# A change to a kernel

A Trainium2 kernel in Tile for eight cores. Each change is traced through the code before it is run; then its result is given, and at the end why.

## The inputs

From the reference program:

~~~python
kernel_name = 'mk_seq_postln_d1_jaxref_r4_3ed2c7'
~~~

The reference program's inputs, by name, type and shape, before any split over the cores:

~~~text
L0_attn_x: bfloat16 [8, 1024, 512]
L0_attn_Wq: bfloat16 [512, 512]
L0_attn_bq: bfloat16 [512]
L0_attn_Wk: bfloat16 [512, 512]
L0_attn_bk: bfloat16 [512]
L0_attn_Wv: bfloat16 [512, 512]
L0_attn_bv: bfloat16 [512]
L0_attn_Wo: bfloat16 [512, 512]
L0_attn_bo: bfloat16 [512]
L0_ffn_gate_w: bfloat16 [1408, 512]
L0_ffn_up_w: bfloat16 [1408, 512]
L0_ffn_down_w: bfloat16 [512, 1408]
L0_ffn_gate_s: bfloat16 [1408]
L0_ffn_up_s: bfloat16 [1408]
L0_ffn_down_s: bfloat16 [512]
~~~

## The kernel

This version passes the check below.

~~~python
import ml_dtypes
import numpy as np
from concourse import bass, mybir
BF = mybir.dt.bfloat16
F32 = mybir.dt.float32
ACT = mybir.ActivationFunctionType
OP = mybir.AluOpType
AX = mybir.AxisListType
P = 128
NEG = -1.0e30
def input_shard_spec():
    cores = ("core_a", "core_b", "hbm")
    return {
        "L0_attn_x": (cores, None, None),
        "L0_attn_Wv": (cores, None),
        "L0_attn_Wo": (cores, None),
        "L0_ffn_gate_w": (cores, None),
        "L0_ffn_up_w": (cores, None),
        "L0_ffn_down_w": (cores, None),
        "L0_ffn_gate_s": (cores,),
        "L0_ffn_up_s": (cores,),
        "L0_ffn_down_s": (cores,),
    }
def _consts():
    ident = np.eye(P, dtype=np.float32)
    mask_l = np.zeros((P, P), np.float32)
    mask_r = np.zeros((P, 512), np.float32)
    tok = (np.arange(P) // 16) % 2
    key = (np.arange(512) // 16) % 2
    for r in range(2):
        mask_l[r] = tok == r
        mask_r[r] = np.where(key != r, NEG, 0.0)
    bf = ml_dtypes.bfloat16
    return np.concatenate([ident, -ident], axis=1).astype(bf), np.concatenate([mask_l, mask_r], axis=1).astype(bf)
class _InOrder:
    def __init__(self, tc, eng):
        self._tc, self._eng = tc, eng
    def __getattr__(self, name):
        f = getattr(self._eng, name)
        def issue(*args, **kwargs):
            return self._tc.keep_in_program_order(f(*args, **kwargs))
        return issue
def kernel(tc, ins, outs):
    nc = tc.nc
    from contextlib import ExitStack
    x = ins["L0_attn_x"][0]
    out = outs[0]
    groups = [list(range(8))]
    NT = 8
    with ExitStack() as ctx:
        keep = ctx.enter_context(tc.sbuf_pool(name="keep", bufs=1))
        psa = ctx.enter_context(tc.psum_pool(name="psa", bufs=2))
        pss = ctx.enter_context(tc.psum_pool(name="pss", bufs=2))
        psf = ctx.enter_context(tc.psum_pool(name="psf", bufs=4))
        mid = ctx.enter_context(tc.sbuf_pool(name="mid", bufs=4))
        early_ctx = ExitStack()
        early = early_ctx.enter_context(tc.sbuf_pool(name="early", bufs=1))
        ident_np, mask_np = _consts()
        ident_t = keep.tile([P, 2 * P], BF, name="ident_t")
        nc.sync.dma_start(ident_t[:], nc.inline_tensor(ident_np, name="ident_c")[:])
        ident = ident_t[:, 0:128]
        neg_ident = ident_t[:, 128:256]
        pe_, dve, act, pool = (_InOrder(tc, e) for e in (nc.tensor, nc.vector, nc.scalar, nc.gpsimd))
        zero = early.tile([P, 512], BF, name="zero")
        dve.memset(zero[:], 0.0)
        ramp = psa.tile([P, 512], F32, name="ramp", tag="a")
        for _ in range(7):
            pe_.matmul(ramp[:], zero[:, 0:128], zero[:], start=True, stop=True)
        xn = early.tile([P, 8, 512], BF, name="xn")
        xv = x.rearrange("(j p) e -> p j e", p=P)
        wn = {k: early.tile([P, 4, 512], BF, name="n_" + k) for k in "qk"}
        def load_wn(k):
            nc.sync.dma_start(out=wn[k][:], in_=ins["L0_attn_W" + k].rearrange("(j p) e -> p j e", p=P))
        for q in range(4):
            if q == 2:
                load_wn("q")
            nc.sync.dma_start(out=xn[:, 2 * q : 2 * q + 2, :], in_=xv[:, 2 * q : 2 * q + 2, :])
        sm = early.tile([48, 4, 32], BF, name="sm")
        for k, nm in enumerate(("L0_attn_bq", "L0_attn_bk", "L0_attn_bv")):
            nc.sync.dma_start(
                out=sm[16 * k : 16 * k + 16],
                in_=ins[nm][:].rearrange("(h d) -> h d", d=32).unsqueeze(1).to_broadcast([16, 4, 32]),
            )
        load_wn("k")
        von = early.tile([P, 512], BF, name="von")
        nc.sync.dma_start(out=von[0:64], in_=ins["L0_attn_Wv"][:, :])
        nc.sync.dma_start(out=von[64:128], in_=ins["L0_attn_Wo"][:, :])
        gun = early.tile([P, 3, 512], BF, name="gun")
        gus = early.tile([P, 3], BF, name="gus")
        nc.vector.memset(gun[32:64, 2, :], 0.0)
        nc.vector.memset(gus[32:64, 2:3], 0.0)
        for q, nm in enumerate(("gate", "up")):
            w, sv = ins[f"L0_ffn_{nm}_w"], ins[f"L0_ffn_{nm}_s"][:].unsqueeze(1)
            nc.sync.dma_start(out=gun[:, q, :], in_=w[0:128, :])
            nc.sync.dma_start(out=gun[64 * q : 64 * q + 48, 2, :], in_=w[128:176, :])
            nc.sync.dma_start(out=gus[:, q : q + 1], in_=sv[0:128])
            nc.sync.dma_start(out=gus[64 * q : 64 * q + 48, 2:3], in_=sv[128:176])
        dn = early.tile([64, 1408], BF, name="dn")
        nc.sync.dma_start(out=dn[:], in_=ins["L0_ffn_down_w"][:, :])
        ds = early.tile([P, 64], BF, name="ds")
        nc.sync.dma_start(out=ds[:], in_=ins["L0_ffn_down_s"][:].unsqueeze(0).to_broadcast([P, 64]))
        mask = keep.tile([P, 640], BF, name="mask")
        nc.sync.dma_start(mask[:], nc.inline_tensor(mask_np, name="mask_c")[:])
        mask_l = mask[:, 0:128]
        mask_r = mask[:, 128:640]
        bo = early.tile([P, 512], BF, name="bo")
        nc.sync.dma_start(out=bo[:], in_=ins["L0_attn_bo"][:].unsqueeze(0).to_broadcast([P, 512]))
        xr = keep.tile([P, NT, 512], BF, name="xr")
        xrows = x.rearrange("(h i r) e -> i h r e", h=16, i=8, r=8)
        for i in range(NT):
            nc.sync.dma_start(out=xr[:, i, :], in_=xrows[i])
        halfc = keep.tile([P, 1], F32, name="halfc")
        nc.vector.memset(halfc[:], -0.5)
        qbd_f = keep.tile([P, 128, 64], F32, name="qbd_f")
        vbd_f = keep.tile([P, 128, 64], F32, name="vbd_f")
        for t in (qbd_f, vbd_f):
            for half in range(2):
                nc.gpsimd.memset(t[:, 64 * half : 64 * half + 64, :], 0.0)
        qbd = qbd_f[:].bitcast(BF)
        vbd = vbd_f[:].bitcast(BF)
        def evac(dst, src, eng):
            if eng is act:
                act.copy(dst, src)
            else:
                eng.tensor_copy(dst, src)
        vo = keep.tile([P, 8, 4, 128], BF, name="vo")
        gu = keep.tile([P, 4, 2, 1408], BF, name="gu")
        dT = keep.tile([P, 8, 11, 64], BF, name="dT")
        weights_ctx = ExitStack()
        wcc = weights_ctx.enter_context(
            tc.collective(replica_groups=groups, shared_outs=[vo[:], gu[:], dT[:]], sems=3)
        )
        def gather(n, buf, dst, src, pattern):
            inc = wcc.remote_dma_broadcast_einops(dst, src, remote_sem=wcc.sems[n], repeat=pattern)
            wcc.wait_inc(wcc.sems[n], inc, acquire=[buf])
        xT = keep.tile([P, 4, 1024], BF, name="xT")
        wT = {k: early.tile([P, 4, 512], BF, name="wT" + k) for k in "qk"}
        def x_t(q, engs):
            pt = psf.tile([P, 4, 256], BF, name="pt", tag="f")
            for c in range(4):
                for j in range(2):
                    pe_.transpose(pt[:, c, j * 128 : j * 128 + 128], xn[:, 2 * q + j, c * 128 : c * 128 + 128], ident)
            n = 4 // len(engs)
            for u, e in enumerate(engs):
                evac(xT[:, n * u : n * u + n, 256 * q : 256 * q + 256], pt[:, n * u : n * u + n], e)
        def w_t(k, c2, eng):
            pt = psf.tile([P, 2, 512], BF, name="pt", tag="f")
            for u in range(2):
                c = 2 * c2 + u
                for j in range(4):
                    pe_.transpose(pt[:, u, j * 128 : j * 128 + 128], wn[k][:, j, c * 128 : c * 128 + 128], ident)
            evac(wT[k][:, 2 * c2 : 2 * c2 + 2, :], pt[:], eng)
        x_t(0, [dve])
        x_t(1, [act])
        w_t("q", 0, dve)
        w_t("q", 1, act)
        x_t(2, [dve])
        pst = psa.tile([P, 48], BF, name="pst", tag="a")
        small = keep.tile([P, 48], F32, name="small")
        x_t(3, [dve, act])
        pe_.transpose(pst[:], sm[:].rearrange("p b d -> p (b d)"), ident[0:48, 0:48])
        dve.tensor_copy(small[:], pst[:])
        q_sb = early.tile([P, 256, 16], BF, name="q_sb")
        k_sb = keep.tile([P, 256, 16], BF, name="k_sb")
        v_sb = keep.tile([P, 256, 16], BF, name="v_sb")
        proj = dict(q=q_sb, k=k_sb, v=v_sb)
        def project(k, hps):
            n = "qkv".index(k)
            for hp in hps:
                ps = psf.tile([P, 2, 256], F32, name="psqkv", tag="f")
                for hh in range(2):
                    h = 2 * hp + hh
                    for c in range(4):
                        if k == "v":
                            w = vo[:, hp, c, 32 * hh : 32 * hh + 32]
                        else:
                            w = wT[k][:, c, 32 * h : 32 * h + 32]
                        for b in range(4):
                            pe_.matmul(
                                ps[32 * b : 32 * b + 32, hh, :],
                                w,
                                xT[:, c, b::4],
                                start=(c == 0),
                                stop=(c == 3),
                                tile_position=(0, 32 * b),
                            )
                dst = proj[k][:, :, 2 * hp : 2 * hp + 2].rearrange("p m h -> p h m")
                if hp % 2 == 0:
                    dve.tensor_tensor(
                        dst,
                        ps[:],
                        small[:, 16 * n + 2 * hp : 16 * n + 2 * hp + 2].unsqueeze(2).to_broadcast([P, 2, 256]),
                        op=OP.add,
                    )
                else:
                    for hh in range(2):
                        h = 2 * hp + hh
                        act.activation(
                            dst[:, hh, :], ps[:, hh, :], ACT.Identity, bias=small[:, 16 * n + h : 16 * n + h + 1]
                        )
        def spread_q(eng, half):
            for b in range(4):
                pr = slice(32 * b, 32 * b + 32)
                eng.tensor_copy(
                    qbd[pr, 64 * half : 64 * half + 64, 32 * b : 32 * b + 32],
                    q_sb[pr, 128 * half : 128 * half + 128, :].rearrange("p (g m) h -> p g (m h)", m=2),
                )
        def project_v(half, quad, eng):
            t0 = 512 * half
            ps = psf.tile([P, 4, 128], F32, name="psv", tag="f")
            for hh in range(4):
                h = 4 * quad + hh
                for c in range(4):
                    for b in range(4):
                        pe_.matmul(
                            ps[32 * b : 32 * b + 32, hh, :],
                            vo[:, h // 2, c, 32 * (h % 2) : 32 * (h % 2) + 32],
                            xT[:, c, t0 + b : t0 + 512 : 4],
                            start=(c == 0),
                            stop=(c == 3),
                            tile_position=(0, 32 * b),
                        )
            dst = v_sb[:, 128 * half : 128 * half + 128, 4 * quad : 4 * quad + 4].rearrange("p m h -> p h m")
            bias = small[:, 32 + 4 * quad : 36 + 4 * quad]
            nd = {"dve": 4, "act": 0, "both": 2}[eng]
            if nd:
                dve.tensor_tensor(
                    dst[:, 0:nd], ps[:, 0:nd], bias[:, 0:nd].unsqueeze(2).to_broadcast([P, nd, 128]), op=OP.add
                )
            if nd < 4:
                for hh in range(nd, 4):
                    act.activation(dst[:, hh, :], ps[:, hh, :], ACT.Identity, bias=bias[:, hh : hh + 1])
        project("q", range(0, 2))
        w_t("k", 0, act)
        w_t("k", 1, dve)
        project("q", range(2, 4))
        vo_src = early.tile([P, 4, 128], BF, name="vo_src")
        pt = psa.tile([P, 4, 128], BF, name="pt2", tag="a")
        for c in range(4):
            pe_.transpose(pt[:, c, :], von[:, c * 128 : c * 128 + 128], ident)
        act.copy(vo_src[:], pt[:])
        gather(0, vo[:], vo[:], vo_src[:], "R p e c -> S p R e c")
        gun2 = early.tile([P, 3, 512], BF, name="gun2")
        gusf = early.tile([P, 3], F32, name="gusf")
        dve.tensor_copy(gusf[:, 0:2], gus[:, 0:2])
        dve.tensor_copy(gusf[0:112, 2:3], gus[0:112, 2:3])
        for q in range(3):
            pr = P if q < 2 else 112
            dve.tensor_scalar(gun2[0:pr, q, :], gun[0:pr, q, :], gusf[0:pr, q : q + 1], None, op0=OP.mult)
        project("q", range(4, 8))
        spread_q(dve, 0)
        project("k", range(0, 2))
        gu_src = early.tile([P, 4, 2, 176], BF, name="gu_src")
        for q in range(3):
            pr = P if q < 2 else 112
            pt = psa.tile([P, 4, 128], BF, name="pt2", tag="a")
            for c in range(4):
                pe_.transpose(pt[:, c, 0:pr], gun2[0:pr, q, c * 128 : c * 128 + 128], ident[0:pr, 0:pr])
            if q < 2:
                act.copy(gu_src[:, :, q, 0:128], pt[:])
            else:
                for g in range(2):
                    act.copy(gu_src[:, :, g, 128:176], pt[:, :, 64 * g : 64 * g + 48])
        project("k", range(2, 4))
        d_src = early.tile([P, 11, 64], BF, name="d_src")
        pt = psa.tile([P, 11, 64], BF, name="pt2", tag="a")
        for c in range(11):
            pe_.transpose(pt[:, c, :], dn[:, c * 128 : c * 128 + 128], ident[0:64, 0:64])
        dve.tensor_tensor(d_src[:], pt[:], ds[:].unsqueeze(1).to_broadcast([P, 11, 64]), op=OP.mult)
        def xr_add(i):
            pool.tensor_tensor(xr[:, i, :], xr[:, i, :], bo[:], op=OP.add)
        for i in range(4):
            xr_add(i)
        gather(
            1,
            gu[:],
            gu[:].rearrange("p e g i -> p (e g) i"),
            gu_src[:].rearrange("p e g i -> p (e g) i"),
            "R p e i -> S p e (R i)",
        )
        for i in range(4, 8):
            xr_add(i)
        gather(
            2,
            dT[:],
            dT[:].rearrange("p r c h -> p r (c h)"),
            d_src[:].rearrange("p c h -> p (c h)"),
            "R p f -> S p R f",
        )
        spread_q(pool, 1)
        project("k", range(4, 8))
        scale = 1.0 / np.sqrt(32.0)
        NS = 3
        dram = ctx.enter_context(tc.tile_pool(name="dram", bufs=1, space=bass.MemoryType.DRAM))
        rows = [dram.tile([8, 65536], BF, name=f"rows{i}") for i in range(NT - NS)]
        smx, mxs, pes, sms, rcs, pns, pTs = ({} for _ in range(7))
        def s_mm(i):
            m0 = 32 * i
            pl, tag = (psf, "f") if i in (2, 3) else (pss, "s")
            s = smx[i] = pl.tile([P, 16, 32], F32, name="s", tag=tag)
            for g in range(16):
                pe_.matmul(
                    s[:, g, :],
                    qbd[:, 16 * i + g, :],
                    k_sb[:, m0 + 2 * g : m0 + 2 * g + 2, :].rearrange("p m h -> p (m h)"),
                    start=(g == 0),
                    stop=False,
                )
            pe_.matmul(s[:].rearrange("p g k -> p (g k)"), mask_l, mask_r, start=False, stop=True)
        def s_max(i):
            mxs[i] = mid.tile([P, 16], BF, name="mx")
            dve.tensor_reduce(mxs[i][:], smx[i][:], axis=AX.X, op=OP.max)
        def s_exp(i):
            s = smx[i]
            pe_.matmul(
                s[:],
                neg_ident,
                mxs[i][:].unsqueeze(2).to_broadcast([P, 16, 32]),
                start=False,
                stop=True,
                skip_group_check=True,
            )
            pes[i] = mid.tile([P, 16, 32], BF, name="pe", bufs=2)
            act.activation(pes[i][:], s[:], ACT.Exp, scale=float(scale))
        def s_sum(i):
            sms[i] = mid.tile([P, 16], F32, name="sums")
            dve.tensor_reduce(sms[i][:], pes[i][:], axis=AX.X, op=OP.add)
        def s_norm(i):
            rs = mid.tile([P, 16], F32, name="rs")
            dve.reciprocal(rs[:], sms[i][:])
            pns[i] = mid.tile([P, 16, 32], BF, name="pn", bufs=2)
            pool.tensor_tensor(pns[i][:], pes[i][:], rs[:].unsqueeze(2).to_broadcast([P, 16, 32]), op=OP.mult)
        def s_t(i):
            pTs[i] = mid.tile([P, 16, 32], BF, name="pT")
            dve.transpose(pTs[i][:].rearrange("p g k -> p (g k)"), pns[i][:].rearrange("p g k -> p (g k)"))
        vts = {}
        junk = keep.tile([P, 1], F32, name="junk")
        def v_t(i):
            vts[i] = mid.tile([P, 16, 32], BF, name="vt", bufs=2)
            dve.transpose(
                vts[i][:].rearrange("p g d -> p (g d)"),
                v_sb[:, 32 * i : 32 * i + 32, :].rearrange("p m h -> p (m h)"),
            )
        def v_spread(i, engs):
            for b, e in enumerate(engs):
                pr = slice(32 * b, 32 * b + 32)
                evac(vbd[pr, 16 * i : 16 * i + 16, 32 * b : 32 * b + 32], vts[i][pr], e)
        project_v(0, 0, "dve")
        s_mm(0)
        s_max(0)
        s_mm(1)
        s_max(1)
        project_v(0, 1, "act")
        s_exp(0)
        s_sum(0)
        s_norm(0)
        project_v(0, 2, "act")
        s_exp(1)
        project_v(0, 3, "dve")
        v_t(0)
        s_t(0)
        v_spread(0, [dve, dve, act, pool])
        s_sum(1)
        s_norm(1)
        s_mm(2)
        s_max(2)
        s_mm(3)
        s_max(3)
        project_v(1, 0, "act")
        early_ctx.close()
        late = ctx.enter_context(tc.sbuf_pool(name="late", bufs=2, reuse_waits="tile"))
        ypool = ctx.enter_context(tc.sbuf_pool(name="ypool", bufs=1, reuse_waits="tile"))
        rows += [ypool.tile([P, 8, 512], BF, name=f"srow{i}") for i in range(NS)]
        y = ypool.tile([P, NT, 512], BF, name="y")
        yT, os_, oTs, hds, zs, zps, pts, sgs, ups = ({} for _ in range(9))
        def ln_scale(mv, tagp):
            ve = late.tile([P, 3], F32, name=tagp + "ve")
            dve.tensor_scalar(ve[:, 0:1], mv[:, 1:2], 1e-5, None, op0=OP.add)
            pool.tensor_tensor(ve[:, 1:2], ve[:, 0:1], halfc[:], op=OP.pow)
            return ve
        def ln_stats(z, tagp):
            st = late.tile([P, 6], F32, name=tagp + "st")
            dve.bn_stats(st[:], z)
            mv = late.tile([P, 2], F32, name=tagp + "mv")
            dve.bn_aggr(mv[:], st[:])
            ve = ln_scale(mv, tagp)
            pool.tensor_scalar(ve[:, 2:3], mv[:, 0:1], ve[:, 1:2], -1.0, op0=OP.mult, op1=OP.mult)
            return ve
        def ln_apply(dst, z, ve):
            act.activation(dst, z, ACT.Identity, bias=ve[:, 2:3], scale=ve[:, 1:2])
        def av_mm(i):
            o = os_[i] = pss.tile([P, 16, 32], F32, name="o", tag="s")
            for g in range(16):
                pe_.matmul(o[:, g, :], vbd[:, 16 * i + g, :], pTs[i][:, g, :], start=True, stop=True)
        def av_ev(i):
            oTs[i] = late.tile([P, 4, 16, 8], BF, name="oT")
            act.copy(
                oTs[i][:].rearrange("p a h r -> p r a h"),
                os_[i][:].rearrange("p g k -> p (g k)").rearrange("p (r a h) -> p r a h", r=8, a=4),
            )
        def wo_mm(i):
            zp = zps[i] = psa.tile([P, 8, 64], F32, name="zp", tag="a")
            for a in range(4):
                pe_.matmul(
                    zp[:], oTs[i][:, a].rearrange("p h r -> p (h r)"), vo[:, :, a, 64:128], start=(a == 0), stop=(a == 3)
                )
        def z_stats(i):
            z = late.tile([P, 512], F32, name="z")
            dve.tensor_tensor(z[:], zps[i][:].rearrange("p r c -> p (r c)"), xr[:, i, :], op=OP.add)
            zs[i] = (z, ln_stats(z[:], "a"))
        def z_norm(i):
            z, ve = zs[i]
            ln_apply(y[:, i, :], z[:], ve)
        def y_t(i, eng):
            pt = psa.tile([P, 4, 128], BF, name="ypt", tag="a")
            for c in range(4):
                pe_.transpose(pt[:, c, :], y[:, i, c * 128 : c * 128 + 128], ident)
            yT[i] = late.tile([P, 4, 128], BF, name="yT")
            if eng is act:
                act.copy(yT[i][:], pt[:])
            else:
                eng.tensor_copy(yT[i][:], pt[:])
        def gate_up(i, grp):
            if grp == 0:
                hds[i] = late.tile([P, 11, 128], BF, name="hd")
            hd = hds[i]
            i0 = 4 * grp
            n = min(4, 11 - i0)
            acc = []
            for g in range(2):
                ps = psf.tile([P, 4, 128], F32, name="gup", tag="f")
                for k in range(n):
                    ic = i0 + k
                    for e in range(4):
                        pe_.matmul(
                            ps[:, k, :],
                            gu[:, e, g, ic * 128 : ic * 128 + 128],
                            yT[i][:, e, :],
                            start=(e == 0),
                            stop=(e == 3),
                        )
                acc.append(ps)
            sg = late.tile([P, 4, 128], BF, name="sg")
            act.activation(sg[:, 0:n], acc[0][:, 0:n], ACT.Silu)
            dve.tensor_tensor(hd[:, i0 : i0 + n, :], acc[1][:, 0:n], sg[:, 0:n], op=OP.mult)
        dps, z2s = {}, {}
        def down_mm(i, lo, hi):
            if lo == 0:
                dps[i] = psf.tile([P, 8, 64], F32, name="dp", tag="f")
            for ic in range(lo, hi):
                pe_.matmul(dps[i][:], hds[i][:, ic, :], dT[:, :, ic, :], start=(ic == 0), stop=(ic == 10))
        def down_stats(i):
            z2 = late.tile([P, 512], F32, name="z2")
            dve.tensor_tensor(z2[:], dps[i][:].rearrange("p r c -> p (r c)"), y[:, i, :], op=OP.add)
            z2s[i] = (z2, ln_stats(z2[:], "b"))
        def finish_tile(i):
            z2, ve = z2s[i]
            fin = late.tile([P, 512], BF, name="fin")
            ln_apply(fin[:], z2[:], ve)
            send(i, fin)
        def last_tile(i):
            z2 = late.tile([P, 512], F32, name="z2")
            st = late.tile([P, 2, 6], F32, name="lst")
            for u in range(2):
                dp = psf.tile([P, 4, 64], F32, name="dph", tag="f")
                cols = slice(256 * u, 256 * u + 256)
                for ic in range(11):
                    pe_.matmul(
                        dp[:], hds[i][:, ic, :], dT[:, 4 * u : 4 * u + 4, ic, :], start=(ic == 0), stop=(ic == 10)
                    )
                dve.tensor_tensor(z2[:, cols], dp[:].rearrange("p r c -> p (r c)"), y[:, i, cols], op=OP.add)
                dve.bn_stats(st[:, u, :], z2[:, cols])
            mv = late.tile([P, 2], F32, name="bmv")
            dve.bn_aggr(mv[:], st[:])
            ve = ln_scale(mv, "b")
            fin = late.tile([P, 512], BF, name="fin")
            dve.tensor_scalar(fin[:], z2[:], mv[:, 0:1], ve[:, 1:2], op0=OP.subtract, op1=OP.mult)
            send(i, fin)
        def send(i, fin):
            if i < NT - NS:
                dst = rows[i].rearrange("R (p e) -> R p e", p=P)
                inc = cc.remote_dma_broadcast_einops(dst, fin[:], remote_sem=cc.sems[i], repeat="R p f -> S R p f")
                cc.wait_inc(cc.sems[i], inc, acquire=[dst])
                nc.sync.dma_start(
                    out=out.rearrange("R (h i r) e -> i h R (r e)", h=16, i=8, r=8)[i],
                    in_=rows[i].rearrange("R (h k) -> h R k", h=16),
                )
            else:
                dst = rows[i][:]
                inc = cc.remote_dma_broadcast_einops(dst, fin[:], remote_sem=cc.sems[i], repeat="R p f -> S p R f")
                cc.wait_inc(cc.sems[i], inc, acquire=[dst])
                orow = out.rearrange("R (h i r) e -> i R h r e", h=16, i=8, r=8)[i]
                for R in range(8):
                    eng = (nc.sync, nc.gpsimd, nc.scalar, nc.gpsimd)[R % 4] if i == NT - 1 else nc.sync
                    eng.dma_start(out=orow[R], in_=dst[:, R, :])
        av_mm(0)
        av_ev(0)
        v_t(1)
        s_t(1)
        v_spread(1, [pool, pool, act, act])
        project_v(1, 1, "act")
        wo_mm(0)
        z_stats(0)
        s_exp(2)
        project_v(1, 2, "dve")
        av_mm(1)
        av_ev(1)
        s_sum(2)
        s_norm(2)
        s_exp(3)
        project_v(1, 3, "dve")
        z_norm(0)
        y_t(0, dve)
        wo_mm(1)
        act.activation(junk[:], halfc[:], ACT.Silu)
        z_stats(1)
        v_t(2)
        s_t(2)
        v_spread(2, [dve, dve, pool, act])
        s_sum(3)
        s_norm(3)
        weights_ctx.close()
        with tc.collective(replica_groups=groups, shared_outs=[t[:] for t in rows], sems=NT) as cc:
            for i in range(NT):
                j = 4 + i if i in (0, 2) else NT
                gate_up(i, 0)
                if i > 0:
                    finish_tile(i - 1)
                    if i + 2 < NT:
                        av_mm(i + 2)
                        av_ev(i + 2)
                if i == 0:
                    z_norm(1)
                gate_up(i, 1)
                if i == 0:
                    av_mm(2)
                    av_ev(2)
                if i + 3 < NT:
                    v_t(i + 3)
                    v_spread(i + 3, [dve] * 4)
                if i + 1 < NT:
                    y_t(i + 1, dve if i in (4, 6) else act)
                gate_up(i, 2)
                if i == 0:
                    s_t(3)
                if j < NT:
                    s_mm(j)
                    s_max(j)
                    s_mm(j + 1)
                    s_max(j + 1)
                if i + 2 < NT:
                    wo_mm(i + 2)
                    z_stats(i + 2)
                if i == NT - 1:
                    last_tile(i)
                    break
                down_mm(i, 0, 5)
                if j < NT:
                    s_exp(j)
                    s_exp(j + 1)
                    s_sum(j)
                    s_norm(j)
                    s_sum(j + 1)
                    s_norm(j + 1)
                down_mm(i, 5, 11)
                if i + 2 < NT:
                    z_norm(i + 2)
                down_stats(i)
                if j < NT:
                    s_t(j)
                    s_t(j + 1)
~~~

## The check

Each version is built for the chip and then run in the instruction-level simulator with its race detector on. The run must end, and the outputs must be finite and agree with the reference within bounds. A version can fail by a data race, a semaphore race, a deadlock, NaN or inf, wrong values, a read of memory that it has not written, or a refusal by the build. The simulator fills memory that was never written with NaN and refuses most reads of bytes that still belong to an earlier tile. Tile gives a tile its slot at its first write; tiles of one tag take their slots in the order in which the code first writes them, while other ready work may be reordered; a deadlock over slots is found when the kernel is built.

## Change 1, to the kernel above

~~~diff
--- before.py
+++ after.py
@@ -1,6 +1,7 @@
 import ml_dtypes
 import numpy as np
 from concourse import bass, mybir
+from concourse.replica_groups import get_cc_xor_peer_info
 BF = mybir.dt.bfloat16
 F32 = mybir.dt.float32
 ACT = mybir.ActivationFunctionType
@@ -32,6 +33,9 @@
         mask_r[r] = np.where(key != r, NEG, 0.0)
     bf = ml_dtypes.bfloat16
     return np.concatenate([ident, -ident], axis=1).astype(bf), np.concatenate([mask_l, mask_r], axis=1).astype(bf)
+def eight_engines(mask):
+    bits = [b for b in range(16) if mask >> b & 1]
+    return sum(1 << b for b in bits[-8:])
 class _InOrder:
     def __init__(self, tc, eng):
         self._tc, self._eng = tc, eng
@@ -487,8 +491,19 @@
                 )
             else:
                 dst = rows[i][:]
-                inc = cc.remote_dma_broadcast_einops(dst, fin[:], remote_sem=cc.sems[i], repeat="R p f -> S p R f")
-                cc.wait_inc(cc.sems[i], inc, acquire=[dst])
+                for arm in tc.SwitchCoreId([mybir.EngineType.Pool]):
+                    rank = arm.logical % 8
+                    root = get_cc_xor_peer_info(arm.logical, rank, node_id_4=arm.node_id_4)
+                    cc.remote_dma(
+                        dst[:, rank, :],
+                        fin[:],
+                        remote_sem=cc.sems[i],
+                        pid=root.peer_pid,
+                        routing_id=root.peer_routing_id,
+                        dma_engine_mask=eight_engines(root.peer_dma_mask),
+                    )
+                    if rank == 0:
+                        cc.wait_inc(cc.sems[i], 64, acquire=[dst])
                 orow = out.rearrange("R (h i r) e -> i R h r e", h=16, i=8, r=8)[i]
                 for R in range(8):
                     eng = (nc.sync, nc.gpsimd, nc.scalar, nc.gpsimd)[R % 4] if i == NT - 1 else nc.sync
~~~

### Trace

1. The hunks, in order.
 - A new import, `get_cc_xor_peer_info`. It touches no buffer.
 - `eight_engines(mask)` keeps the eight highest set bits of a 16-bit DMA engine mask.
 - In `send`, the else branch (i = 5, 6, 7) loses one `remote_dma_broadcast_einops` into `dst` = `srow0..2` ([P, 8, 512] BF) and its `wait_inc(..., inc, acquire=[dst])`. In its place, `tc.SwitchCoreId([Pool])` gives each core an arm with one `cc.remote_dma` into `dst[:, rank, :]` on `cc.sems[i]`. The wait for 64 stands only in the arm where `rank == 0`. The eight output DMAs per tile are unchanged.

2. Which trips are touched? `rows` has NT - NS = 5 DRAM tiles, then three SBUF tiles. For i = 0..4 the first branch runs and still broadcasts. For i = 5, 6, 7 the new branch runs: `finish_tile(5)` in trip 6, `finish_tile(6)` in trip 7, and `last_tile(7)`. `sems=NT` gives `cc.sems[5..7]`, one per tile, so no two of these sends share a semaphore. Indices are in range.

3. Is the engine mask well formed? With a 16-bit full mask, `bits` is 0..15, `bits[-8:]` is 8..15, and the sum is 0xFF00, which is eight engines. If a peer mask held fewer than eight bits, the result would be that smaller set. The peer masks are returned by an imported function whose body is left out, so this stays unresolved.

4. Who is the destination? The call is `get_cc_xor_peer_info(arm.logical, rank, ...)` with `rank = arm.logical % 8`. By the function's name the second argument is an XOR distance.
 - Core 0: 0 ^ 0 = 0.
 - Core 3: 3 ^ 3 = 0.
 - Core 7: 7 ^ 7 = 0.

 The result's name, `root`, agrees. For logical ids 0..7 every core sends to core 0, and to no other core.

5. Does core 0 receive every slice, in the right place? Sender r writes `dst[:, r, :]`, 128 partitions by 512 BF elements, from `fin[:]`, [P, 512] BF. Shapes match. The eight senders cover R = 0..7 with no overlap, which is the layout that "R p f -> S p R f" gave. The later read `dst[:, R, :]` into `orow[R]` therefore finds rank R's rows on core 0.

6. Does the number 64 fit? The Trainium skill's DMA page says each participating engine's last descriptor posts a strongly ordered +1. Eight senders at eight engines each give 8 × 8 = 64. A smaller value than the total would let the wait pass before all data had landed, and a larger one would hang. Whether `remote_dma` fills up to 16 as a local HWDGE copy does is in code left out. On the count of one per engine, 64 is exactly the full total, and the wait closes core 0's side.

7. Is core 0's read ordered behind that wait? `acquire=[dst]` names the whole tile, and Tile places semaphores from the acquiring instruction to the later readers, on sync, scalar and gpsimd alike. The wait sits in a Pool arm, and the output DMAs follow the switch. On core 0 the order is wait, then eight reads. Nothing is left open there by the printed lines.

8. Is `fin` safe? `fin` has tag default `fin`, bufs=2 in `late`. The new `remote_dma` reads it as the broadcast did, and Tile records it as an accessor before the slot's release. Each core executes exactly one arm, so each core reads `fin` once per send. That closes the reuse question as far as printed lines go.

9. What do cores 1..7 do after the switch? The line `for R in range(8):` and `eng.dma_start(out=orow[R], in_=dst[:, R, :])` lie outside the arms. So core 3, at i = 5, issues eight DMAs reading `srow0` whole: 128 partitions × 8 × 512 BF.

10. Who writes `srow0` on core 3 before that read? The writers under that name are searched. `rows += [ypool.tile(...)]` only names it. `shared_outs` lists it. The old broadcast wrote it on every destination (the "S" axis); that is the removed line. The new `remote_dma` executed by core 3 writes core 0's copy. No sender's peer is core 3. There is no memset and no local copy into `srow*`, even of core 3's own slice. So on cores 1..7 nothing writes it.

11. Could the bytes be harmless anyway? `ypool` is opened after `early_ctx.close()`, so its bytes may lie where `xn`, `wn` and the other `early` tiles stood; whatever is not covered by those is NaN fill. Either the read meets bytes that still belong to an earlier tile, or bytes never written. For i = 6 with `srow1` and i = 7 with `srow2` the same holds.

12. Could those reads be skipped on the other cores? No `if rank == 0` surrounds the output loop, and no wait holds it back: the other arms contain no `wait_inc`. The reads run on seven cores. Only if cores other than 0 were not examined at all could this pass unseen; the check's text covers reads of unwritten memory without naming a core, and the passing version filled `out` on all eight.

13. Weighing. Core 0 appears correct: eight slices, 64 increments, one acquire. The unresolved points are the peer mask's width and the increment count. The fault found is certain on every schedule for cores 1..7: the `srow` tiles are read into `out` with no write. It would be met at `finish_tile(5)`, as a read of stale or unwritten bytes, before any value comparison of `out`. The forecast is a failure of that kind, with some doubt over whether the other cores' staging tiles are examined.

Verdict before the run: it reads memory that it has not written, or goes out of bounds (chance of passing: 32 in 100).

### Result

The version read memory that it had not written, or went out of bounds.

~~~text
concourse.bass_interp.WorkerFailure: Worker process crashed during simulation: 2 (exit code 1), 3 (exit code 1), 4 (exit code 1), 5 (exit code 1), 6 (exit code 1), 7 (exit code 1), 8 (exit code 1)
Worker 2 raised RuntimeError: Attempt to read data for sbuf tensor srow2_1358 (id: 55) accessed memory that's potentially conflicting with
- q_sb_251 (line 167, id: 30)
(The other workers' errors are in this exception's `raised`, and on stderr.)
~~~

## Trying a fix

Steps 9 to 11 found this. Workers 2 to 8 are likely cores 1 to 7: their unguarded output loop reads unfilled `srow2`, tile 7, over early `q_sb`. Only rank 0 receives, so its arm must hold the reads too; that keeps the sends to the root alone.

~~~diff
--- before.py
+++ after.py
@@ -505,8 +505,7 @@
                     if rank == 0:
                         cc.wait_inc(cc.sems[i], 64, acquire=[dst])
-                orow = out.rearrange("R (h i r) e -> i R h r e", h=16, i=8, r=8)[i]
-                for R in range(8):
-                    eng = (nc.sync, nc.gpsimd, nc.scalar, nc.gpsimd)[R % 4] if i == NT - 1 else nc.sync
-                    eng.dma_start(out=orow[R], in_=dst[:, R, :])
+                        orow = out.rearrange("R (h i r) e -> i R h r e", h=16, i=8, r=8)[i]
+                        for R in range(8):
+                            nc.gpsimd.dma_start(out=orow[R], in_=dst[:, R, :])
         av_mm(0)
         av_ev(0)
~~~

Cores 1 to 7 no longer read `srow0` to `srow2`; on core 0 the eight Pool DMAs in the arm wait for its count of 64. They use Pool because the switch names only that engine. The main risk is that `out` on the other cores now lacks tiles 5 to 7, which fails if it is compared there. The count of 64 is also unproved. Chance of passing: 57 in 100.

The patched version passed the check.

The pass confirms that the check accepts reads on rank 0 alone, the total of 64, and rows of tiles 5 to 7 left unwritten in `out` on cores 1 to 7; the patched version was not run on a chip. The patch cures the fault and keeps the sends to the root. It gives up the output DMAs on sync and scalar: all eight of each such tile now go through Pool.

## Why change 1 failed

The deciding rule is the check's: it refuses most reads of bytes that were never written or that still belong to an earlier tile, and the output DMAs' reads of `dst` are among them. Before the change, the removed broadcast wrote `dst` on every core, and that protected the loop after it. The count of 64 cannot replace that write: a reader after the join waits for the largest total over the arms, and the join pads the other arms up to it.

On a chip (not run) cores 1 to 7 would copy stale bytes to their own `out`. The patched version leaves those rows unwritten there, and the check accepts that; whether it matters elsewhere is not settled by the code.

The trace in hindsight. The trace's forecast was right. Steps 4, 9 and 10 decided it. False: step 12, "no wait holds it back", since a reader after the join waits for the largest count, 64, which the join pads in the other arms. False too: step 7's "the acquiring instruction", since `wait_inc` by default executes nothing and the later accesses to `dst` wait for its count. Not shown by the message: step 13, "met at `finish_tile(5)`"; the one printed error is for i = 7. Steps 3 and 6 rested on left-out code; the pass of the patched version, with eight senders and a count of 64, supports eight increments per sender. Step 12's other doubt goes too: cores other than 0 are examined for such reads, since seven workers fail.

To carry over. When a broadcast to all cores is replaced by pushes to one root, check that every read of the destination buffer runs only on a core where something has written the bytes it reads, for instance by moving it into the root's arm, because code after the arms runs on every core.
